# A change to a kernel

A Trainium2 kernel in raw Bass. Each change is traced through the code before it is run; then its result is given, and at the end why.

## The inputs

From the reference program:

~~~python
kernel_name = 'mk_audio_tower_d2_tok_audfeat256_r4_43ecfc'
~~~

The reference program's inputs, by name, type and shape:

~~~text
x: float32 [32, 750, 64]
L0_tok_score_proj: float32 [64, 1]
L0_attn_ln_gamma: float32 [64]
L0_attn_ln_beta: float32 [64]
L0_attn_Wq: float32 [64, 64]
L0_attn_bq: float32 [64]
L0_attn_Wk: float32 [64, 64]
L0_attn_bk: float32 [64]
L0_attn_Wv: float32 [64, 64]
L0_attn_bv: float32 [64]
L0_attn_Wpos: float32 [64, 64]
L0_attn_u_bias: float32 [4, 16]
L0_attn_v_bias: float32 [4, 16]
L0_attn_Wout: float32 [64, 64]
L0_attn_bout: float32 [64]
L0_ffn_gate_w: float32 [64, 8]
L0_ffn_gate_b: float32 [8]
L0_ffn_W1: float32 [8, 64, 128]
L0_ffn_b1: float32 [8, 128]
L0_ffn_W2: float32 [8, 128, 64]
L0_ffn_b2: float32 [8, 64]
L1_attn_x_r: float32 [8, 2048, 64]
L1_attn_y: float32 [8, 2048, 64]
L1_attn_W_in: float32 [64, 64]
L1_attn_b_in: float32 [64]
L1_attn_W_slice: float32 [8, 64]
L1_attn_b_slice: float32 [64]
L1_attn_temperature: float32 [1, 8, 1, 1]
L1_attn_W_q: float32 [8, 8]
L1_attn_b_q: float32 [8]
L1_attn_W_k: float32 [8, 8]
L1_attn_b_k: float32 [8]
L1_attn_W_v: float32 [8, 8]
L1_attn_b_v: float32 [8]
L1_attn_W_out: float32 [64, 64]
L1_attn_b_out: float32 [64]
L1_ffn_hl_w: float32 [4, 16, 64]
L1_ffn_hl_b: float32 [4, 16]
L1_ffn_wq: float32 [4, 4, 16, 16]
L1_ffn_wk: float32 [4, 16, 16]
L1_ffn_wv: float32 [4, 16, 16]
L1_ffn_gate_w: float32 [4, 4, 64]
L1_ffn_gate_b: float32 [4, 4]
L1_ffn_ln_g: float32 [16]
L1_ffn_ln_b: float32 [16]
L1_ffn_fc1_w: float32 [16, 16]
L1_ffn_fc1_b: float32 [16]
L1_ffn_fc2_w: float32 [16, 16]
L1_ffn_fc2_b: float32 [16]
L1_ffn_fnorm_g: float32 [16]
L1_ffn_fnorm_b: float32 [16]
L1_ffn_fgate_w: float32 [4, 64]
~~~

## The kernel

This version passes the check below. Parts that the changes do not touch are left out, as marked.

~~~python
from contextlib import ExitStack
import numpy as np
import concourse.bass as bass
from concourse import mybir
F32 = mybir.dt.float32
BF16 = mybir.dt.bfloat16
ALU = mybir.AluOpType
ACT = mybir.ActivationFunctionType
AX = mybir.AxisListType.X
NB = 32
N_IN = 750
S = N_IN // 2
D = 64
TP = 125
CI = N_IN // TP
NT = S // TP
H0, DH = 4, 16
NE, DE = 8, 128
HS, DS, G = 8, 8, 64
PS = HS // 2
# ... lines 21 to 28 left out
class Pack:
    def __init__(self):
        self.parts, self.at, self.width = [], {}, 0
    def add(self, name, array):
        array = np.asarray(array)
        rows, shape = array.shape[0], array.shape[1:]
        cols = int(np.prod(shape))
        self.at[name] = (rows, self.width, shape)
        self.parts.append(array.reshape(rows, cols))
        self.width += cols
    def build(self, dtype):
        out = np.zeros((128, self.width), dtype)
        at = 0
        for part in self.parts:
            out[:part.shape[0], at:at + part.shape[1]] = part
            at += part.shape[1]
        return out
    def view(self, tile, name):
        rows, at, shape = self.at[name]
# ... lines 48 to 53 left out
def shape_constants():
# ... lines 55 to 72 left out
    last = np.zeros((TP, NT, H0))
# ... lines 74 to 77 left out
    tie = np.zeros((TP, CI, N_IN))
    for t in range(CI):
# ... lines 80 to 87 left out
    pick = np.zeros((96, H0, TP))
    for h in range(H0):
# ... lines 90 to 95 left out
    b.add("earlier", np.tile(np.tril(np.ones((NE, NE)), -1).reshape(1, NE * NE), (TP, 1)))
# ... lines 97 to 110 left out
def weight_layout(w):
# ... lines 112 to 127 left out
    for h in range(H0):
        at = 64 if h % 2 == 0 else 0
# ... lines 130 to 133 left out
    va = z(96, H0, 32)
    va[:, :, :DH] = wv.reshape(96, H0, DH)
# ... lines 136 to 140 left out
    qT = z(DH, H0, 66)
    qT[:, :, :D] = g["Wq"].reshape(D, H0, DH).transpose(2, 1, 0)
    qT[:, :, D] = g["bq"].reshape(H0, DH).T
    qT[:, :, D + 1] = g["v_bias"].T
    posT = g["Wpos"].reshape(D, H0, DH).transpose(2, 1, 0)
# ... lines 146 to 154 left out
    k.add("b2", np.tile(m["b2"], (3, 1)))
# ... lines 156 to 205 left out
    k.add("wposT_swap", posT.reshape(DH, H0, D // 2, 2)[..., ::-1].reshape(DH, H0, D))
# ... lines 207 to 209 left out
        self.sem, self.base, self.n = sem, 0, 0
    def up(self, instruction):
        instruction.then_inc(self.sem, 1)
        self.n += 1
    def wait(self, eng):
        eng.wait_ge(self.sem, self.base + self.n)
    def link(self, eng, instruction):
        self.up(instruction)
        self.wait(eng)
def wait(eng, sem, value):
    if not isinstance(value, int) or value > 0:
        eng.wait_ge(sem, value)
def rounds(eng, step, lags, tally, n, period=2):
    peel = lags + period
    peel += (n - peel) % period
    for t in range(peel):
        if t == peel - period:
            before = tally.n
        step(t, t % period)
    per = tally.n - before
# ... lines 230 to 240 left out
def alive(b, n):
    return not isinstance(b, int) or 0 <= b < n
class Core:
    def __init__(self, nc, ctx, packs, nb):
        self.nc, self.nb = nc, nb
        fpack, bpack, wpack = packs
        self.sb = lambda name, shape, dt=F32: ctx.enter_context(nc.sbuf_tensor(name, shape, dt))
        self.sem = lambda name: nc.alloc_semaphore(name=name)
# ... lines 249 to 254 left out
        self.bank = ctx.enter_context(nc.psum_tensor("psum", [128, 8, 512], F32))
        self.h = self.sb("h_all", [TP, nb, NT * D])
        self.half = self.sb("minus_half", [TP, 4 * NT])
def score_tokens(k, x_dram, fpack_dram, bpack_dram, wpack_dram, s_dram, t):
    nc, nb = k.nc, k.nb
    tiles = nb * CI
    chunk = 4 * CI if nb % 4 == 0 else CI
# ... lines 262 to 269 left out
    with ExitStack() as ctx:
        xs = ctx.enter_context(nc.sbuf_tensor("x_chunks", [TP, 2, chunk, D], F32))
        prod = ctx.enter_context(nc.sbuf_tensor("prod", [TP, chunk, D], F32))
# ... lines 273 to 290 left out
        def _(dve):
# ... lines 292 to 306 left out
            w = W("score_w").rearrange("p (o f) -> p o f", o=1).to_broadcast((TP, chunk, D))
# ... lines 308 to 324 left out
            own.link(dve, nc.vector.tensor_scalar(t.gate[:], t.gate[:], 1.0, None, ALU.add))
            own.link(dve, nc.vector.reciprocal(t.gate[:], t.gate[:]))
            dve.wait_ge(const_loaded, 32)
            for par in range(2):
                for h in range(H0):
# ... lines 330 to 332 left out
            for n in range(2):
                own.up(nc.vector.tensor_copy(t.RW[0:D + 2, n, :], k.bank[0:D + 2, 2 + n, 0:H0 * D]))
        @block.scalar
        def _(act):
            act.wait_ge(scored, 1)
            nc.scalar.activation(t.gate[:], t.score[:], ACT.Exp, scale=-1.0).then_inc(gate_exp, 1)
        @block.tensor
        def _(pe):
            pe.wait_ge(w_loaded, 16)
            for n, name in enumerate(("wposT", "wposT_swap")):
                for h in range(H0):
# ... lines 344 to 351 left out
class SelectAttend:
    def __init__(self, k, ctx):
        nb = k.nb
        sb = lambda name, shape, dt=F32: ctx.enter_context(k.nc.sbuf_tensor(name, shape, dt))
        self.x = sb("x_tokens", [TP, 2, CI, D])
        self.score = sb("score", [TP, nb * CI])
        self.gate = sb("gate", [TP, nb * CI])
        self.s_row = sb("s_row", [TP, 2, N_IN])
        self.s_loc = sb("s_loc", [TP, CI])
# ... lines 361 to 367 stand in the diff
        self.rstd = sb("rstd", [TP, NT])
        self.xn = sb("xn", [TP, NT, 128])
        self.xT = sb("xT", [96, 2, S + 1])
        self.RW = sb("RW", [96, 2, H0 * D])
        self.rot = sb("rot", [128, 4, S])
        self.Q = sb("Q", [128, 2 * H0, 2, S])
        self.K = sb("K", [128, 2, H0, S])
        self.q_tok = sb("q_tok", [TP, NT, D])
        self.v_aug = sb("v_aug", [TP, 2, NT, 128])
        self.v_next = sb("v_next", [TP, 2, NT, D])
        self.qk = sb("qk_next", [TP, NT, D])
        self.s_next = sb("s_next", [TP, NT, H0])
        self.mx = sb("mx", [TP, NT, H0])
# ... lines 381 to 387 stand in the diff
        self.ctx = sb("ctx", [TP, NT, 128])
        self.ctxT = sb("ctxT", [96, S])
    def Qb(self, par):
        return self.Q[:, par * H0:(par + 1) * H0]
def select_attend(k, t, x_dram, s_dram):
    nc, nb, F, B, W, bank = k.nc, k.nb, k.F, k.B, k.W, k.bank
    sem = lambda n: k.sem("a_" + n)
    row_loaded, x_loaded, ranked, hot_ready, gathered, h_copied = map(sem, ("row_loaded", "x_loaded", "ranked", "hot", "gathered", "h_copied"))
    var_ready, rstd_ready, xn_ready, x_turned, xT_ready = map(sem, ("var", "rstd", "xn", "x_turned", "xT"))
    pv_ready, pa_ready = sem("proj_for_dve"), sem("proj_for_act")
    pv_free, pa_free = sem("proj_by_dve"), sem("proj_by_act")
# ... lines 399 to 404 stand in the diff
    def q_unit(it):
        return ((0, 0, 0, TP * (it + 1)), (1, TP * it, TP * (it + 1), TP * (NT - it)))
    def k_unit(jt):
        return ((0, TP * jt, 0, TP * (NT - jt)), (1, 0, TP * (NT - jt), TP * (jt + 1)))
    def rows(h):
# ... lines 410 to 415 stand in the diff
            def step(b, par):
                if alive(b, nb):
                    wait(sp, ranked, (b - 1) * CI)
                    wait(sp, x_loaded, b * 16)
                    wait(sp, row_loaded, b * 16)
                    sp.dma_start(t.s_row[:, par, :], s_row_of(b)).then_inc(row_loaded, 16)
                    sp.dma_start(t.x[:, par], x_dram[bass.ds(b, 1)].rearrange("o (c p) f -> p (o c) f", p=TP)
                                 ).then_inc(x_loaded, 16)
            def s_row_of(b):
                flat = s_dram.rearrange("(b c) p -> b (c p)", c=CI)
                return flat[bass.ds(b, 1), :].to_broadcast((TP, N_IN))
            rounds(sp, step, 3, Tally(own_sp), nb)
        @block.tensor
        def _(pe):
            def project(b, par, third):
# ... lines 431 to 444 left out
                if third < 2:
                    cols = slice(third * 128, (third + 1) * 128)
                    fill(0, [(full(1), t.RW[:, 0, cols], x)])
                    fill(1, [(full(2), W("wck")[:, third, :], x)])
                    fill(0, [(full(0), t.RW[:, 1, cols], x)])
# ... lines 450 to 455 left out
            def scores_for_exp(b, par, n):
                jt, h = units[n]
                if n == 0:
                    pe.wait_ge(maxT_ready, b + 1)
                wait(pe, e_done, b * NU + n - 1)
                out = bank[0:TP, 4 + n % 2, :]
                key = t.K[0:rows(h), par, h, jt * TP:(jt + 1) * TP]
                for part, q0, c0, cols in k_unit(jt):
                    nc.tensor.matmul(out[:, c0:c0 + cols], key, t.Qb(par)[0:rows(h), h, part, q0:q0 + cols],
                                     start=part == 0, stop=False, skip_group_check=True)
                    nc.tensor.matmul(out[:, c0:c0 + cols], B("pick_head")[:, h, :], t.maxT[:, par, q0:q0 + cols],
                                     start=False, stop=False, skip_group_check=True)
                nc.tensor.matmul(out[:, 0:TP], B("ident_b")[0:TP, 0:TP], B("m_low_k"),
                                 start=False, stop=False, skip_group_check=True)
                w = TP if jt == 0 else 2 * TP
                nc.tensor.matmul(out[:, 4 * TP - w:4 * TP], B("ident_b")[0:TP, 0:TP], B("m_up_k")[:, 2 * TP - w:],
                                 start=False, stop=True, skip_group_check=True).then_inc(e_ready, 1)
            def scores_for_max(b, par, n):
                it, h = units[n]
                if n == 0:
                    pe.wait_ge(Q_rows, (b + 1) * 2)
                    pe.wait_ge(pa_free, b * 5 + 5)
                wait(pe, m_free, b * NU + n - 1)
                out = bank[0:TP, 6 + n % 2, :]
                for part, j0, c0, cols in q_unit(it):
                    nc.tensor.matmul(out[:, c0:c0 + cols], t.Qb(par)[0:rows(h), h, part, it * TP:(it + 1) * TP],
                                     t.K[0:rows(h), par, h, j0:j0 + cols],
                                     start=part == 0, stop=False, skip_group_check=True)
                nc.tensor.matmul(out[:, it * TP:(it + 1) * TP], B("ident_b")[0:TP, 0:TP], B("m_low_q"),
                                 start=False, stop=False, skip_group_check=True)
                w = TP if it == NT - 1 else 2 * TP
                c0 = TP * (it + 1)
                nc.tensor.matmul(out[:, c0:c0 + w], B("ident_b")[0:TP, 0:TP], B("m_up_q")[:, 0:w],
# ... lines 489 to 502 stand in the diff
                for it in range(NT):
                    last = nc.tensor.transpose(bank[0:TP, 3, it * 128:(it + 1) * 128],
                                               t.cT[:, it * TP:(it + 1) * TP], F("ident"))
                last.then_inc(ctx_turned, 1)
# ... lines 507 to 518 left out
            def turn_max(b):
                pe.wait_ge(neg_ready, b + 1)
                pe.wait_ge(pa_free, min(5 * b + 9, 5 * nb) if isinstance(b, int) else b * 5 + 9)
                for it in range(NT):
                    last = nc.tensor.matmul(bank[0:96, 2, it * TP:(it + 1) * TP], t.neg_max[:, it, :],
                                            B("ident_b")[0:TP, 0:TP], start=True, stop=True)
# ... lines 525 to 537 stand in the diff
                for it in range(NT):
                    last = nc.tensor.transpose(bank[:, 0, it * TP:(it + 1) * TP], t.xn[:, it, :],
                                               F("ident")[0:TP, 0:TP])
                last.then_inc(x_turned, 1)
            def step(r, par):
# ... lines 543 to 550 left out
                for n in range(NU):
# ... lines 552 to 559 left out
                if alive(b2, nb):
                    weigh_values(b2, par, NU - 2)
                    weigh_values(b2, par, NU - 1)
# ... lines 563 to 566 left out
        def _(dve):
            own = Tally(own_dve)
            def projections(b, par, third):
                n = b * 6
                if third < 2:
                    wait(dve, Q_rows, b * 2 + third)
# ... lines 573 to 588 left out
                own.link(dve, nc.vector.tensor_reduce(flat3(t.s_next[:]), t.qk[:].rearrange("p a (h d) -> p (a h) d", h=H0),
                                                      AX, ALU.add))
                own.up(nc.vector.tensor_tensor(t.s_next[:], t.s_next[:], F("no_next"), ALU.add))
            def maxima(b, n):
# ... lines 593 to 595 left out
                dve.wait_ge(m_ready, b * NU + n + 1)
                nc.vector.tensor_reduce(t.mx[:, it, h:h + 1], bank[0:TP, 6 + n % 2, 0:4 * TP], AX,
                                        ALU.max).then_inc(m_free, 1)
            def negate_max(b):
                dve.wait_ge(m_free, (b + 1) * NU)
                own.link(dve, nc.vector.tensor_tensor(t.mx[:], t.mx[:], t.s_next[:], ALU.max))
                wait(dve, neg_turned, b)
                nc.vector.tensor_scalar(t.neg_max[:, :, 0:H0], t.mx[:], -1.0, None, ALU.mult).then_inc(neg_ready, 1)
                dve.wait_ge(neg_ready, b + 1)
                nc.vector.tensor_tensor(t.s_next[:], t.s_next[:], t.neg_max[:, :, 0:H0], ALU.add).then_inc(snext_ready, 1)
            def take(b, par):
# ... lines 607 to 615 stand in the diff
                wait(dve, ranked, b * CI + c)
                nc.vector.scalar_tensor_tensor(t.counted[:], t.s_row[:, par, :], t.s_loc[:, c:c + 1], B("tie")[:, c, :],
                                               ALU.subtract, ALU.is_ge,
                                               accum_out=t.rank[:, c:c + 1]).then_inc(ranked, 1)
            def one_hot(b):
                wait(dve, gathered, b)
                dve.wait_ge(ranked, (b + 1) * CI)
                for c in range(CI):
                    last = nc.vector.tensor_scalar(t.hot[:, c, :], F("iota"), t.rank[:, c:c + 1], None, ALU.is_equal)
                last.then_inc(hot_ready, 1)
            def divide(b, par):
                dve.wait_ge(enext_ready, b + 1)
                e = t.e_next[:, par, :]
                wide = lambda v: v.rearrange("p (a o) -> p a o", o=1).to_broadcast((TP, NT * H0, DH))
                own.up(nc.vector.tensor_tensor(t.e_v[:], t.v_next[:, par].rearrange("p a (h d) -> p (a h) d", h=H0),
# ... lines 631 to 639 left out
                for it in range(NT):
                    heads = slice(it * H0, (it + 1) * H0)
                    last = nc.vector.tensor_tensor(t.ctx[:, it, 0:D].rearrange("p (h d) -> p h d", h=H0), t.e_v[:, heads, :],
                                                   den[:, heads].rearrange("p (h o) -> p h o", o=1)
                                                   .to_broadcast((TP, H0, DH)), ALU.mult)
# ... lines 645 to 661 left out
            def normalise(b):
# ... lines 663 to 665 left out
                for it in range(NT):
                    last = nc.vector.tensor_scalar(t.xn[:, it, 0:D], t.h_new[:, it * D:(it + 1) * D],
                                                   t.mv[:, it, 0:1], t.rstd[:, it:it + 1], ALU.subtract, ALU.mult)
                last.then_inc(xn_ready, 1)
            def step(r, par):
# ... lines 671 to 680 left out
                for n in range(NU):
                    if alive(b1, nb):
                        maxima(b1, n)
                    if alive(r, nb):
                        if n < CI:
                            count(r, par, n)
                        if n == CI:
                            one_hot(r)
# ... lines 689 to 696 left out
        def _(act):
            def projections(b, par, third):
                n = b * 5
                if third == 0:
                    wait(act, e_ready, (b - 1) * NU)
                if third < 2:
                    for i in range(2):
                        act.wait_ge(pa_ready, n + 2 * third + i + 1)
                        for h in (2 * third, 2 * third + 1):
                            at = D if h % 2 == 0 else 0
                            src = bank[at:at + 32, 2, 0:S]
                            if i == 0:
                                last = nc.scalar.copy(t.K[at:at + 32, par, h, :], src)
                            else:
                                last = nc.scalar.copy(t.Qb(par)[at:at + 32, h, :, :],
                                                      src.rearrange("p (o q) -> p o q", o=1).to_broadcast((32, 2, S)))
# ... lines 713 to 727 stand in the diff
                act.wait_ge(ctxT_turned, b + 1)
                wait(act, out_ready, b)
                nc.scalar.copy(t.ctxT[0:D, :], bank[0:D, 3, 0:S]).then_inc(ctxT_ready, 1)
            def keep_max(b, par):
                act.wait_ge(neg_turned, b + 1)
                wait(act, e_ready, (b - 1) * NU)
                nc.scalar.copy(t.maxT[:, par, :], bank[0:96, 2, 0:S]).then_inc(maxT_ready, 1)
            def weigh_next(b, par):
                act.wait_ge(snext_ready, b + 1)
# ... lines 737 to 742 stand in the diff
                nc.scalar.activation(t.xT[0:D, par, 0:S], bank[0:D, 0, 0:S], ACT.Identity, bias=W("beta"),
                                     scale=W("gamma")).then_inc(xT_ready, 1)
            def step(r, par):
                b1, b2, b3 = r - 1, r - 2, r - 3
                if alive(b3, nb):
                    keep_context(b3)
                for third in range(3):
                    if alive(b1, nb):
                        projections(b1, 1 - par, third)
                    if third == 0 and alive(b2, nb):
                        weigh_next(b2, par)
                    if third == 1:
                        if alive(b3, nb):
# ... lines 756 to 764 stand in the diff
        @block.gpsimd
        def _(pool):
            own = Tally(own_pool)
            def rotations(b, par):
                wait(pool, e_ready, (b - 1) * NU)
                for p in range(2):
                    pool.wait_ge(pv_free, b * 6 + 2 * p + 2)
                    for h in (2 * p, 2 * p + 1):
                        at = 0 if h % 2 == 0 else D
                        for part, cols in ((0, S), (1, S - 1)):
                            a = t.rot[at:at + D, 2 * part, 0:cols]
# ... lines 776 to 781 stand in the diff
                own.link(pool, nc.gpsimd.tensor_tensor(t.rstd[:], t.rstd[:], F("eps_eps")[:, 0:NT], ALU.add))
                nc.gpsimd.tensor_tensor(t.rstd[:], t.rstd[:], k.half[:, 0:NT], ALU.pow).then_inc(rstd_ready, 1)
            def step(r, par):
# ... lines 785 to 790 stand in the diff
    def __init__(self, k, ctx, phase, bank=0, slots=2):
        nc = k.nc
        self.bank = k.bank[:, bank]
        sb = lambda name, shape, dt=F32: ctx.enter_context(nc.sbuf_tensor(phase + name, shape, dt))
        sem = lambda n: k.sem(phase + n)
# ... lines 796 to 811 left out
        for it in range(NT):
# ... lines 813 to 816 left out
        for it in range(NT):
# ... lines 818 to 825 left out
    def apply(self, dve, b):
# ... lines 827 to 830 left out
        for it in range(NT):
            last = nc.vector.tensor_scalar(self.xn[:, it, 0:D], self.h[:, it * D:(it + 1) * D], self.mv[:, it, 0:1],
                                           self.rstd[:, it:it + 1], ALU.subtract, ALU.mult)
# ... lines 834 to 837 left out
        for it in range(NT):
# ... lines 839 to 841 left out
    def keep(self, act, b, par, users):
# ... lines 843 to 846 left out
        nc.scalar.copy(self.xT[0:D, par, :], self.bank[0:D, 0:S]).then_inc(self.kept, 1)
def experts(k):
    nc, nb, F, B, W, bank = k.nc, k.nb, k.F, k.B, k.W, k.bank
    with ExitStack() as ctx:
        sb = lambda name, shape, dt=F32: ctx.enter_context(nc.sbuf_tensor("x_" + name, shape, dt))
        sem = lambda n: k.sem("x_" + n)
# ... lines 853 to 855 left out
        ahead, same = sb("ahead", [TP, NT, NE, NE], BF16), sb("same", [TP, NT, NE, NE], BF16)
# ... lines 857 to 865 left out
        own_x = [Tally(sem("own" + n)) for n in ("pe", "act", "pool")]
# ... lines 867 to 869 left out
        def _(pe):
            pe.wait_ge(cleared, 1)
            def up(b, par, e):
                n = b * NE + e
                if e == 0:
                    pe.wait_ge(cw_kept, b + 1)
                wait(pe, gelu_done, n - 1)
                nc.tensor.matmul(bank[:, 2 + e % 2, 0:S], W("w1")[:, e, :], norm.xT[:, par, :], start=True,
                                 stop=True).then_inc(hid_ready, 1)
                wait(pe, weighed, n - 1)
                nc.tensor.matmul(bank[:, 4 + e % 2, 0:S], B("pick_expert")[:, e, :], partsT[:, par, :], start=True,
                                 stop=True).then_inc(spread, 1)
            def go_down(b, e):
# ... lines 883 to 887 left out
                nc.tensor.matmul(bank[at:at + D, 6, 0:S], W("w2")[:, e, :], hidw[:, e % 2, :], start=e < 2,
                                 stop=e >= NE - 2, skip_group_check=True).then_inc(down, 1)
            def gate(b, par):
# ... lines 891 to 902 left out
            def finish(b, par):
                pe.wait_ge(y_kept, b + 1)
                wait(pe, added, b)
                for it in range(NT):
                    cols = slice(it * TP, (it + 1) * TP)
                    nc.tensor.matmul(bank[0:TP, 7, it * D:(it + 1) * D], yT[:, cols], F("two_halves"), start=True,
                                     stop=False, skip_group_check=True)
                    last = nc.tensor.matmul(bank[0:TP, 7, it * D:(it + 1) * D], partsTf[:, par, cols], W("b2"),
                                            start=False, stop=True, skip_group_check=True)
                last.then_inc(out_ready, 1)
            def step(r, par):
                b1, b2, b3 = r - 1, r - 2, r - 3
                for e in range(NE):
# ... lines 916 to 921 left out
                    if alive(r, nb):
# ... lines 923 to 925 left out
                        if e == 4:
                            gate(r, par)
                    if alive(b1, nb) and e == 7:
                        pe.wait_ge(norm.kept, min(r + 1, nb) if isinstance(r, int) else r + 1)
# ... lines 930 to 934 left out
        def _(act):
# ... lines 936 to 940 left out
            def keep_weights(b, par):
                act.wait_ge(cw_turned, b + 1)
                wait(act, spread, (b - 2) * NE)
                nc.scalar.copy(partsT[0:3 * NE, par, :], bank[0:3 * NE, 0, 0:S])
                wait(act, out_ready, b - 2)
                nc.scalar.copy(partsTf[:, par, :], bank[0:3 * NE, 0, 0:S]).then_inc(cw_kept, 1)
            def step(r, par):
# ... lines 948 to 955 left out
                if alive(b2, nb):
                    act.wait_ge(down, b2 * NE + NE)
                    wait(act, out_ready, b2)
                    nc.scalar.copy(yT[:], bank[:, 6, 0:S]).then_inc(y_kept, 1)
            rounds(act, step, 2, own_x[1], nb, 3)
        @block.vector
        def _(dve):
# ... lines 963 to 973 left out
            over_e = lambda a: a.rearrange("p (t o) -> p t o", o=1).to_broadcast((TP, NT, NE))
            def shift(b):
# ... lines 976 to 979 left out
                nc.vector.tensor_tensor(v3(shifted[:]), v3(lg), over_e(top[:]), ALU.subtract).then_inc(shift_ready, 1)
            CHOOSE = 3
            def choose(b, third):
                if third == 0:
# ... lines 984 to 987 left out
                    other = prob[:].rearrange("p (t o e) -> p t o e", t=NT, o=1).to_broadcast((TP, NT, NE, NE))
                    mine = prob[:].rearrange("p (t e o) -> p t e o", t=NT, o=1).to_broadcast((TP, NT, NE, NE))
                    own.up(nc.vector.tensor_tensor(same[:], other, mine, ALU.is_equal))
                    own.up(nc.vector.tensor_tensor(ahead[:], other, mine, ALU.is_gt))
                if third == 1:
                    own.wait(dve)
                    early = B("earlier").rearrange("p (o e) -> p o e", o=1).to_broadcast((TP, NT, NE * NE))
# ... lines 995 to 998 left out
                if third == 2:
# ... lines 1000 to 1004 left out
                    own.link(dve, nc.vector.tensor_tensor(rest[:], cw[:], parts[:, :, 0:NE], ALU.subtract))
                    own.link(dve, nc.vector.tensor_copy(parts[:, :, NE:2 * NE], rest[:]))
                    nc.vector.tensor_tensor(parts[:, :, 2 * NE:], rest[:], parts[:, :, NE:2 * NE],
                                            ALU.subtract).then_inc(cw_ready, 1)
# ... lines 1009 to 1037 left out
def slices(k):
    nc, nb, F, W, bank = k.nc, k.nb, k.F, k.W, k.bank
    R = HS * DS1
    with ExitStack() as ctx:
        sb = lambda name, shape, dt=F32: ctx.enter_context(nc.sbuf_tensor("s_" + name, shape, dt))
        sem = lambda n: k.sem("s_" + n)
# ... lines 1044 to 1046 left out
        E, ET = sb("E", [TP, NT, HS * G]), sb("ET", [128, 2, PS, S])
# ... lines 1048 to 1062 left out
        own_x = [Tally(sem("own" + n)) for n in ("pe", "act", "pool")]
# ... lines 1064 to 1066 left out
        def _(pe):
# ... lines 1068 to 1084 left out
            def turn_weights(b, p):
                pe.wait_ge(e_done, b + 1)
                wait(pe, eT_done, b * PS + p - 1)
                for it in range(NT):
                    last = nc.tensor.transpose(bank[:, 6 + p % 2, it * TP:(it + 1) * TP], E[:, it, p * 128:(p + 1) * 128],
                                               F("ident")[0:TP, 0:TP])
                last.then_inc(g_ready, 1)
            def gather_slices(b):
                pe.wait_ge(tin_ready, b + 1)
                flat = tin[:].rearrange("p (t h) d -> p t (h d)", t=NT)
                for p in range(PS):
                    for it in range(NT):
                        last = nc.tensor.matmul(bank[:, 1, p * 2 * DS1:(p + 1) * 2 * DS1],
                                                E[:, it, p * 128:(p + 1) * 128],
# ... lines 1099 to 1126 left out
            def spread(b, par):
                pe.wait_ge(OB_ready, b + 1)
                for p in range(PS):
                    last = nc.tensor.matmul(bank[32 * p:32 * p + 32, 0, 0:S], OB[:, p, :], ET[:, par, p, :], start=True,
                                            stop=True, skip_group_check=True)
# ... lines 1132 to 1138 left out
            def project_out(b):
                pe.wait_ge(att_ready, b + 1)
                for it in range(NT):
                    out = bank[0:TP, 0, it * D:(it + 1) * D]
                    nc.tensor.matmul(out, attT[:, it * TP:(it + 1) * TP], W("w_out_s"), start=True, stop=False,
                                     skip_group_check=True)
                    last = nc.tensor.matmul(out, norm.xT[D:D + 1, 0, it * TP:(it + 1) * TP], W("b_out_s")[D:D + 1, :],
                                            start=False, stop=True, skip_group_check=True)
                last.then_inc(res_ready, 1)
            def step(r, par):
                b1, b2, b3 = r - 1, r - 2, r - 3
                one_, two, three = alive(b1, nb), alive(b2, nb), alive(b3, nb)
                if three:
                    pe.wait_ge(norm.kept, min(r, nb) if isinstance(r, int) else r)
                    pe.wait_ge(rT_kept, min(r - 1, nb) if isinstance(r, int) else r - 1)
# ... lines 1154 to 1182 left out
        def _(act):
            def exps(b):
                act.wait_ge(sh_ready, (b + 1) * NT)
                wait(act, sl_ready, b)
                nc.scalar.activation(E[:], shifted[:], ACT.Exp).then_inc(e_done, 1)
            def keep_weights(b, par, p):
                act.wait_ge(g_ready, b * PS + p + 1)
                wait(act, out_ready, b - 1)
                nc.scalar.copy(ET[:, par, p, :], bank[:, 6 + p % 2, 0:S]).then_inc(eT_done, 1)
            def keep_projected(b):
                act.wait_ge(kqv_ready, b + 1)
                wait(act, o_ready, b)
                nc.scalar.copy(kq[:], bank[0:R, 5, 0:128])
                nc.scalar.copy(vals[:], bank[:, 5, 128:128 + PS * DS]).then_inc(kq_kept, 1)
            def attention_exps(b):
                act.wait_ge(shA_ready, b + 1)
                wait(act, OB_ready, b)
                for hh in range(2):
                    rows = slice(hh * G, (hh + 1) * G)
                    last = nc.scalar.activation(EA[rows, :, rows], shA[rows], ACT.Exp)
                last.then_inc(eA_done, 1)
            def step(r, par):
# ... lines 1205 to 1214 left out
                if two:
                    act.wait_ge(eA_turned, b2 + 1)
                    wait(act, o_ready, b2)
                    nc.scalar.copy(EAT[:], bank[:, 5, :]).then_inc(eAT_kept, 1)
                if one_:
# ... lines 1220 to 1223 left out
                    nc.scalar.copy(rT[:, 1 - par, :], bank[:, 0, 0:S]).then_inc(rT_kept, 1)
# ... lines 1225 to 1228 left out
        def _(dve):
# ... lines 1230 to 1243 left out
            own.up(nc.vector.tensor_tensor(WL[0:D + 1].rearrange("p (h g) -> p h g", h=HS),
                                           bank[0:D + 1, 6, :].rearrange("p (h g) -> p h g", h=HS),
                                           rtemp[0:D + 1].rearrange("p (h o) -> p h o", o=1)
                                           .to_broadcast((D + 1, HS, G)), ALU.mult))
            nc.vector.tensor_tensor(MB[:], bank[0:R, 7, 0:R], F("slice_block"), ALU.mult).then_inc(folded_kept, 1)
            nc.vector.memset(norm.carry[:], 0.0).then_inc(set_up, 1)
            def less_max(b, it):
# ... lines 1251 to 1255 left out
                nc.vector.tensor_tensor(by_head(shifted[:, it, :]), by_head(bank[0:TP, 2 + it, :]),
                                        own_top.rearrange("p (h o) -> p h o", o=1).to_broadcast((TP, HS, G)),
                                        ALU.subtract).then_inc(sh_ready, 1)
            def divide(b):
                dve.wait_ge(e_done, b + 1)
                own.link(dve, nc.vector.tensor_reduce(sumv[:], E[:].rearrange("p t (h g) -> p (t h) g", h=HS), AX, ALU.add))
# ... lines 1262 to 1266 left out
                nc.vector.tensor_tensor(tin[:, :, 0:DS], bank[0:TP, 1, 0:NT * D].rearrange("p (a d) -> p a d", d=DS),
                                        r.to_broadcast((TP, NT * HS, DS)), ALU.mult)
                nc.vector.tensor_copy(tin[:, :, DS:DS1], r).then_inc(tin_ready, 1)
                wait(dve, r_turned, b)
                for it in range(NT):
                    last = nc.vector.tensor_copy(
                        rwide[:, it, :].rearrange("p (q c) -> p q c", q=PS)[:, :, 0:2 * DS].rearrange("p q (h d) -> p q h d", h=2),
                        rsum[:, it * HS:(it + 1) * HS].rearrange("p (q h o) -> p q h o", q=PS, o=1)
                        .to_broadcast((TP, PS, 2, DS)))
                last.then_inc(rwide_ready, 1)
            def slice_tokens(b):
# ... lines 1278 to 1285 left out
                for hh in range(2):
                    rows, cols = slice(hh * G, (hh + 1) * G), slice(hh * DS1, hh * DS1 + DS)
                    last = nc.vector.tensor_tensor(owned[rows, :, cols], sl[rows, :, cols],
                                                   rnorm[rows, :].rearrange("p (a o) -> p a o", o=1)
                                                   .to_broadcast((G, PS, DS)), ALU.mult)
                last.then_inc(tok_ready, 1)
            def turned_tokens(b):
# ... lines 1293 to 1300 left out
                nc.vector.tensor_tensor(keys[:], F("own_pair"), bothT[:].rearrange("p (o g) -> p o g", o=1)
                                        .to_broadcast((R, PS, G)), ALU.mult).then_inc(keys_ready, 1)
            def shift(b):
# ... lines 1304 to 1307 left out
                nc.vector.tensor_tensor(shA[:], sc, topA[:].rearrange("p (a o) -> p a o", o=1)
                                        .to_broadcast((128, PS, G)), ALU.subtract).then_inc(shA_ready, 1)
            def attended(b):
# ... lines 1311 to 1316 left out
                for hh in range(2):
                    rows = slice(hh * G, (hh + 1) * G)
                    last = nc.vector.tensor_tensor(OB[rows, :, hh * DS:(hh + 1) * DS], o[rows],
                                                   sumA[rows, :].rearrange("p (a o) -> p a o", o=1)
                                                   .to_broadcast((G, PS, DS)), ALU.mult)
# ... lines 1322 to 1365 left out
    nc, W, bank = k.nc, k.W, k.bank
# ... lines 1367 to 1398 left out
def query_experts(k, res, qk_dram, out):
    nc, nb, F, B, W, bank = k.nc, k.nb, k.F, k.B, k.W, k.bank
    units = [(0, (h,), 3 * TP) for h in range(HE)] + [(1, (0, 1), 2 * TP), (1, (2, 3), 2 * TP), (2, (0, 1, 2, 3), TP)]
    UE = len(units)
    LAG = 4
    NU = EE * UE
# ... lines 1405 to 1407 left out
    with ExitStack() as ctx:
        sb = lambda name, shape, dt=F32: ctx.enter_context(nc.sbuf_tensor("qe_" + name, shape, dt))
        sem = lambda n: k.sem("q_" + n)
# ... lines 1411 to 1416 left out
        v_aug, nz = sb("v_aug", [TP, 3, NT, 128]), sb("nz", [128, 3, S])
        top, neg, maxT = sb("top", [TP, NT, QE]), sb("neg", [TP, NT, QE], BF16), sb("maxT", [QE, S], BF16)
        E, cT = sb("E", [TP, 4, 512]), sb("cT", [128, EE, S])
# ... lines 1420 to 1445 left out
        own_x = [Tally(sem("own" + n)) for n in ("pe", "act", "sp")]
        block = ctx.enter_context(nc.Block())
        steps = {i * (NU + LAG) // 30: i for i in range(30)}
# ... lines 1449 to 1451 left out
        def _(sp):
            rows_of = qk_dram.rearrange("(a d) p i s -> p d a i s", d=DH2)
            keys_of = qk_dram.rearrange("(h a d) p i s -> a p i d h s", a=2, d=DH2)
            def stack(b, par):
                wait(sp, e_ready, (b - 2) * NU)
# ... lines 1457 to 1465 left out
            def step(r, par):
# ... lines 1467 to 1469 left out
                if alive(b, nb):
                    sp.wait_ge(h_ready, (b + 1) * 16)
                    wait(sp, stored, b * 16)
                    sp.dma_start(out[bass.ds(b, 1)].rearrange("o (c p) f -> p (o c) f", p=TP),
# ... lines 1474 to 1477 left out
        def _(pe):
# ... lines 1479 to 1499 left out
            def mask(out, heads, cols, at, name):
                out = out[:, 0:len(heads) * cols].rearrange("p (i c) -> p i c", c=cols)[:, :, at:at + TP]
                rhs = B(name).rearrange("p (o c) -> p o c", o=1).to_broadcast((TP, len(heads), TP))
                return nc.tensor.matmul(out, B("ident_b")[0:TP, 0:TP], rhs, start=False, stop=True, skip_group_check=True)
            def scores_for_max(b, par, n):
                e, u = divmod(n, UE)
                back, heads, cols = units[u]
                it = NT - 1 - back
                out = bank[0:TP, 6 + n % 2, :]
                wait(pe, m_read, b * NU + n - 1)
                for i, h in enumerate(heads):
                    nc.tensor.matmul(out[:, i * cols:(i + 1) * cols], Q[0:RS, par, h * EE + e, it * TP:(it + 1) * TP],
                                     K[0:RS, par, h, 0:cols], start=i == 0, stop=False, skip_group_check=True)
                mask(out, heads, cols, cols - TP, "m_low_q").then_inc(m_ready, 1)
            def scores_for_exp(b, par, n):
                e, u = divmod(n, UE)
                jt, heads, cols = units[u]
# ... lines 1517 to 1519 left out
                wait(pe, e_done, b * NU + n - 1)
# ... lines 1521 to 1523 left out
                mask(out, heads, cols, 0, "m_low_k").then_inc(e_ready, 1)
            def weigh_values(b, par, n):
                e, u = divmod(n, UE)
                jt, heads, cols = units[u]
                pe.wait_ge(e_done, b * NU + n + 1)
# ... lines 1529 to 1535 left out
            def turn_max(b):
                pe.wait_ge(neg_ready, b + 1)
                pe.wait_ge(nz_done, min(b + 2, nb) if isinstance(b, int) else b + 2)
# ... lines 1539 to 1606 left out
        def _(act):
            def first_part(b, i):
                act.wait_ge(p_ready, b * (NP + 1) + i + 1)
                if i == 0:
                    wait(act, parts_stored, b * 16)
                nc.scalar.copy(parts[:, 0, i, :], bank[:, 1, 0:S]).then_inc(hi_done, 1)
            def keep_values(b, par):
                act.wait_ge(p_ready, (b + 1) * (NP + 1))
                wait(act, v_done, (b - 2) * NU)
                nc.scalar.copy(flat3(v_aug[:, par]), bank[0:TP, 1, 0:NT * 128]).then_inc(v_kept, 1)
            def exponentials(b, n):
                _, heads, cols = units[n % UE]
                act.wait_ge(e_ready, b * NU + n + 1)
                wait(act, v_done, b * NU + n - 3)
                used = slice(0, len(heads) * cols)
                nc.scalar.activation(E[:, n % 4, used], bank[0:TP, 4 + n % 2, used], ACT.Exp).then_inc(e_done, 1)
            def tail(b, n):
# ... lines 1624 to 1629 left out
                if n == 4:
                    act.wait_ge(g_ready, b + 1)
                    nc.scalar.activation(flat3(gex[:]), flat3(gl[:]), ACT.Exp).then_inc(gex_done, 1)
# ... lines 1633 to 1635 left out
                if n == 14:
                    act.wait_ge(fx_turned, b + 1)
                    wait(act, h1T_ready, b)
                    nc.scalar.copy(fxT[0:D, :], bank[0:D, 3, 0:S]).then_inc(fxT_kept, 1)
# ... lines 1640 to 1642 left out
                if n == 25:
                    act.wait_ge(fo_turned, b + 1)
                    wait(act, fl_ready, b)
                    nc.scalar.copy(foT[:], bank[0:D, 3, 0:S]).then_inc(foT_kept, 1)
                if n == 27:
                    act.wait_ge(fs_ready, b + 1)
                    nc.scalar.activation(fl[:], fl[:], ACT.Exp).then_inc(fex_done, 1)
            def step(r, par):
                b1, b2, b3 = r - 1, r - 2, r - 3
                for n in range(NU + LAG):
                    if alive(b2, nb):
                        if n == 1:
                            act.wait_ge(neg_turned, b2 + 1)
                            wait(act, max_stacked, b2 * 16)
                            nc.scalar.copy(maxT[:], bank[0:QE, 1, 0:S]).then_inc(maxT_kept, 1)
# ... lines 1658 to 1674 left out
        def _(dve):
# ... lines 1676 to 1697 left out
            def maxima(b, n):
                e, u = divmod(n, UE)
                back, heads, cols = units[u]
# ... lines 1701 to 1703 left out
                dve.wait_ge(m_ready, b * NU + n + 1)
# ... lines 1705 to 1707 left out
            def negate_max(b):
                dve.wait_ge(m_read, (b + 1) * NU)
# ... lines 1710 to 1726 left out
            def tail(b, par, n):
# ... lines 1728 to 1735 left out
                if n == 4:
# ... lines 1737 to 1741 left out
                    nc.vector.tensor_tensor(heads, heads, gtop[:].rearrange("p (a o) -> p a o", o=1)
                                            .to_broadcast((TP, NT * HE, EE)), ALU.subtract).then_inc(g_ready, 1)
# ... lines 1744 to 1787 left out
                if n == 27:
# ... lines 1789 to 1791 left out
                    nc.vector.tensor_tensor(fl[:].rearrange("p (t h) -> p t h", t=NT), lg,
                                            fs[:].rearrange("p (t o) -> p t o", o=1).to_broadcast((TP, NT, HE)),
                                            ALU.subtract).then_inc(fs_ready, 1)
# ... lines 1795 to 1811 left out
            def leave_rest(b, i):
                dve.wait_ge(hi_done, b * NP + i + 1)
                wait(dve, parts_done, (b - 1) * NP + i + 1)
                nc.vector.tensor_tensor(rest[:, i, :], bank[:, 1, 0:S], parts[:, 0, i, :],
                                        ALU.subtract).then_inc(rest_ready, 1)
# ... lines 1817 to 1841 left out
            def keep_context(b, par, e):
                dve.wait_ge(v_done, b * NU + UE * (e + 1))
# ... lines 1844 to 1847 left out
        def _(pool):
            own = Tally(own_pool)
            def other_parts(b, i):
                pool.wait_ge(rest_ready, b * NP + i + 1)
                own.link(pool, nc.gpsimd.tensor_tensor(parts[:, 1, i, :], rest[:, i, :], zeros[:], ALU.add))
                nc.gpsimd.tensor_tensor(parts[:, 2, i, :], rest[:, i, :], parts[:, 1, i, :],
                                        ALU.subtract).then_inc(parts_done, 1)
# ... lines 1855 to 1903 left out
    nb = x.shape[0]
# ... lines 1905 to 1910 left out
~~~

## The check

Each version is built for the chip and then run in the instruction-level simulator with its race detector on. The run must end, and the outputs must be finite and agree with the reference within bounds. A version can fail by a data race, a semaphore race, a deadlock, NaN or inf, wrong values, a read of memory that it has not written, or a refusal by the build. The simulator fills memory that was never written with NaN and refuses most reads of bytes that still belong to an earlier tile.

## Change 1, to the kernel above

~~~diff
--- before.py
+++ after.py
@@ -361,7 +361,9 @@
         self.xg = sb("x_gated", [TP, CI, D])
         self.counted = sb("counted", [TP, N_IN], BF16)
         self.rank = sb("rank", [TP, CI])
-        self.hot = sb("one_hot", [TP, CI, S])
+        self.hot = sb("one_hot", [TP, CI, S], BF16)
+        self.x3 = sb("x_three", [TP, CI, 3, D], BF16)
+        self.x_rest = sb("x_left", [TP, CI, D])
         self.h_new = sb("h_new", [TP, NT * D])
         self.stats = sb("stats", [TP, NT, 6])
         self.mv = sb("mean_var", [TP, NT, 2])
@@ -381,7 +383,7 @@
         self.neg_max = sb("neg_max", [TP, NT, 96], BF16)
         self.maxT = sb("maxT", [96, 2, S], BF16)
         self.e_next = sb("e_next", [TP, 2, NT * H0])
-        self.E = sb("E", [TP, 4, 4 * TP])
+        self.E = sb("E", [TP, 8, 4 * TP])
         self.cT = sb("cT", [128, S])
         self.e_v = sb("e_v", [TP, NT * H0, DH])
         self.den = sb("den", [TP, NT, H0])
@@ -399,6 +401,7 @@
     Q_rows = sem("Q_rows")
     m_ready, m_free, e_ready, e_done, pv_done = map(sem, ("m_ready", "m_free", "e_ready", "e_done", "pv_done"))
     neg_ready, neg_turned, maxT_ready, snext_ready, enext_ready = map(sem, ("neg", "neg_turned", "maxT", "snext", "enext"))
+    xg_ready, x_first, x_split = sem("x_gated"), sem("x_first"), sem("x_split")
     cT_ready, ctx_turned, ctx_ready, ctxT_turned, ctxT_ready, out_ready, out_added = map(
         sem, ("cT", "c_turned", "ctx", "ctx_turned", "ctxT", "out", "out_added"))
     own_dve, own_act, own_pool, own_pe, own_sp = map(sem, ("own_dve", "own_act", "own_pool", "own_pe", "own_sp"))
@@ -410,6 +413,9 @@
         return 96 if h % 2 == 0 else 128
     units = [(tile, h) for tile in range(NT) for h in range(H0)]
     NU = len(units)
+    def slot_free(b, n):
+        before = n - 8 if n >= 8 else (n + 8 if n < NU - 8 else n) - NU
+        return b * NT + before // H0 + 1
     with nc.Block() as block:
         @block.sync
         def _(sp):
@@ -489,14 +495,18 @@
                                  start=False, stop=True, skip_group_check=True).then_inc(m_ready, 1)
             def weigh_values(b, par, n):
                 jt, h = units[n]
+                if h < H0 - 1:
+                    return
                 pe.wait_ge(e_done, b * NU + n + 1)
-                if n == 0:
+                if jt == 0:
                     wait(pe, out_added, b)
                 for part, q0, c0, cols in k_unit(jt):
-                    last = nc.tensor.matmul(bank[32 * h:32 * h + 32, 3, q0:q0 + cols],
-                                            t.v_aug[:, par, jt, 32 * h:32 * h + 32], t.E[:, n % 4, c0:c0 + cols],
-                                            start=(jt == 0 and part == 0), stop=(jt == NT - 1 and part == 1),
-                                            skip_group_check=True)
+                    for g in range(H0):
+                        last = nc.tensor.matmul(bank[32 * g:32 * g + 32, 3, q0:q0 + cols],
+                                                t.v_aug[:, par, jt, 32 * g:32 * g + 32],
+                                                t.E[:, (jt * H0 + g) % 8, c0:c0 + cols],
+                                                start=(jt == 0 and part == 0), stop=(jt == NT - 1 and part == 1),
+                                                skip_group_check=True)
                 last.then_inc(pv_done, 1)
             def turn_context(b):
                 pe.wait_ge(cT_ready, b + 1)
@@ -525,13 +535,15 @@
                 last.then_inc(neg_turned, 1)
             def gather(b):
                 pe.wait_ge(hot_ready, b + 1)
+                pe.wait_ge(x_split, b + 1)
                 wait(pe, xT_ready, b)
                 wait(pe, pv_free, b * 6)
                 for it in range(NT):
                     for c in range(CI):
-                        last = nc.tensor.matmul(bank[0:TP, 0, it * D:(it + 1) * D],
-                                                t.hot[:, c, it * TP:(it + 1) * TP], t.xg[:, c, :],
-                                                start=c == 0, stop=c == CI - 1)
+                        for i in range(3):
+                            last = nc.tensor.matmul(bank[0:TP, 0, it * D:(it + 1) * D],
+                                                    t.hot[:, c, it * TP:(it + 1) * TP], t.x3[:, c, i, :],
+                                                    start=c == 0 and i == 0, stop=c == CI - 1 and i == 2)
                 last.then_inc(gathered, 1)
             def turn_tokens(b):
                 pe.wait_ge(xn_ready, b + 1)
@@ -607,9 +619,9 @@
                 own.up(nc.vector.tensor_scalar(t.s_loc[:], t.score[:, bass.ds(b * CI, CI)], 1.0, None, ALU.mult))
                 wait(dve, gathered, b)
                 dve.wait_ge(x_loaded, (b + 1) * 16)
-                own.up(nc.vector.tensor_tensor(t.xg[:], t.x[:, par],
-                                               t.gate[:, bass.ds(b * CI, CI)].rearrange("p (c o) -> p c o", o=1)
-                                               .to_broadcast((TP, CI, D)), ALU.mult))
+                nc.vector.tensor_tensor(t.xg[:], t.x[:, par],
+                                        t.gate[:, bass.ds(b * CI, CI)].rearrange("p (c o) -> p c o", o=1)
+                                        .to_broadcast((TP, CI, D)), ALU.mult).then_inc(xg_ready, 1)
                 own.wait(dve)
                 dve.wait_ge(row_loaded, (b + 1) * 16)
             def count(b, par, c):
@@ -713,15 +725,15 @@
                         last.then_inc(pa_free, 1)
                     return
                 act.wait_ge(pa_ready, n + 5)
-                wait(act, pv_done, (b - 1) * NU)
+                wait(act, pv_done, (b - 1) * NT)
                 nc.scalar.copy(flat3(t.v_aug[:, par]), bank[0:TP, 2, 0:NT * 128]).then_inc(pa_free, 1)
             def exponentials(b, n):
                 act.wait_ge(e_ready, b * NU + n + 1)
-                wait(act, pv_done, b * NU + n - 3)
-                nc.scalar.activation(t.E[:, n % 4], bank[0:TP, 4 + n % 2, 0:4 * TP], ACT.Exp,
+                wait(act, pv_done, slot_free(b, n))
+                nc.scalar.activation(t.E[:, n % 8], bank[0:TP, 4 + n % 2, 0:4 * TP], ACT.Exp,
                                      scale=float(D) ** -0.5).then_inc(e_done, 1)
             def keep_context(b):
-                act.wait_ge(pv_done, (b + 1) * NU)
+                act.wait_ge(pv_done, (b + 1) * NT)
                 wait(act, ctx_turned, b)
                 nc.scalar.copy(t.cT[:], bank[:, 3, 0:S]).then_inc(cT_ready, 1)
             def keep_divided(b):
@@ -737,6 +749,9 @@
                 wait(act, out_added, b - 1)
                 nc.scalar.activation(t.e_next[:, par, :], flat3(t.s_next[:]), ACT.Exp,
                                      scale=float(D) ** -0.5).then_inc(enext_ready, 1)
+            def first_part(b):
+                act.wait_ge(xg_ready, b + 1)
+                nc.scalar.copy(t.x3[:, :, 0, :], t.xg[:]).then_inc(x_first, 1)
             def receive(b, par):
                 act.wait_ge(x_turned, b + 1)
                 wait(act, pv_ready, (b - 1) * 6)
@@ -756,9 +771,11 @@
                             keep_divided(b3)
                         if alive(b2, nb):
                             keep_max(b2, par)
-                if alive(b2, nb):
-                    for n in range(NU):
+                for n in range(NU):
+                    if alive(b2, nb):
                         exponentials(b2, n)
+                    if alive(r, nb) and n == 1:
+                        first_part(r)
                 if alive(r, nb):
                     receive(r, par)
             rounds(act, step, 3, Tally(own_act), nb)
@@ -776,6 +793,12 @@
                             c = t.rot[at:at + D, 2 * part + 1, 0:cols]
                             last = nc.gpsimd.tensor_tensor(t.Qb(par)[at:at + D, h, part, 0:cols], a, c, ALU.add)
                     last.then_inc(Q_rows, 1)
+            def other_parts(b):
+                pool.wait_ge(x_first, b + 1)
+                own.up(nc.gpsimd.tensor_tensor(t.x_rest[:], t.xg[:], t.x3[:, :, 0, :], ALU.subtract))
+                own.link(pool, nc.gpsimd.tensor_tensor(t.x3[:, :, 1, :], t.xg[:], t.x3[:, :, 0, :], ALU.subtract))
+                nc.gpsimd.tensor_tensor(t.x3[:, :, 2, :], t.x_rest[:], t.x3[:, :, 1, :],
+                                        ALU.subtract).then_inc(x_split, 1)
             def normalise(b):
                 pool.wait_ge(var_ready, b + 1)
                 own.link(pool, nc.gpsimd.tensor_tensor(t.rstd[:], t.mv[:, :, 1], F("one_eps")[:, 0:NT], ALU.mult))
@@ -785,6 +808,7 @@
                 if alive(r - 1, nb):
                     rotations(r - 1, 1 - par)
                 if alive(r, nb):
+                    other_parts(r)
                     normalise(r)
             rounds(pool, step, 3, own, nb)
 class Norm:
~~~

### Trace

1. The diff, hunk by hunk.
- `hot` becomes BF16; new `x3` [125,6,3,64] BF16 and `x_rest` [125,6,64] F32.
- `E` grows from 4 to 8 slots.
- New semaphores `xg_ready`, `x_first`, `x_split`.
- New `slot_free(b, n)`.
- `weigh_values` acts only at h=3, runs four heads into bank 3, and raises `pv_done` once per jt.
- `gather` waits on `x_split` and multiplies `hot` by three `x3` parts into bank 0.
- `take`: the `xg` write raises `xg_ready` instead of `own`.
- ACT: `pv_done` waits rescaled to NT; `E` slot is `n % 8`.
- ACT `first_part` writes `x3[:,:,0]`, called at n==1.
- Pool `other_parts` writes `x_rest`, `x3[:,:,1]`, `x3[:,:,2]`, called before `normalise`.

2. Constants. CI=6, NT=3, NU=12. `pv_done` now rises 3 per batch, at n=3, 7, 11. After batch b, tile jt, it holds 3b+jt+1. `keep_context` waits (b+1)·3, the end of batch b. The `v_aug` copy waits (b-1)·3, the end of batch b-2, the last reader of that parity. Both counts agree with the new rate.

3. Does `slot_free` protect `E`? The unit n writes slot n%8, and the reader uses `(jt * H0 + g) % 8`, the same slot. Units 0–3 use slots 0–3, 4–7 use 4–7, 8–11 use 0–3.
- n=0..3: before = n+8-12 = -4..-1, floor division gives -1, value 3b. The previous user is jt=2 of b-1, done at 3(b-1)+3 = 3b. Correct.
- n=4..7: before = n-12 = -8..-5, floor gives -2, value 3b-1. The previous user is jt=1 of b-1, done at 3(b-1)+2 = 3b-1. Correct.
- n=8..11: before = 0..3, value 3b+1, jt=0 of b. Correct.
For b=0 the values 0 and -1 are skipped by `wait`, and 1 is waited. For b=31 the values are 93, 92, 94. n is a Python integer, so the floor is taken at build time. On the read side, `pe.wait_ge(e_done, b * NU + n + 1)` at n=3, 7, 11 covers all four exponentials of the tile.

4. Can PE and ACT block on `pv_done`? The tail of PE's step calls `weigh_values` for NU-2 and NU-1, which points to a lag of two inside the loop; the loop lines 552 to 559 are left out. With that lag, weigh(3) is issued near n=5 and needs `e_done` 12b+4, which needs only scores 0..3. exp(8) waits for weigh(3), and `scores_for_exp(10)` waits for exp(8); weigh(3) is issued earlier. No cycle forms here. The `out_added` wait moves from n=0 to n=3, still ahead of the first write to bank 3.

5. Does the reordered accumulation in bank 3 hold? jt=0, part 0 covers q 0..375 with `start=True` for each g, on partitions 32g..32g+32. The Trainium skill, PSUM — Partial Sum Buffer, states that the first matmul clears bits per bank and quadrant, and that groups in different quadrants are independent. Each head keeps its own order: jt0 part 0, jt0 part 1 (q 0..125, adds), then later tiles. All four use rows 0..125, so they are column tiles and not differing row tiles. The sums are unchanged.

6. `gather` operands and values. `hot` holds 0 or 1, exact in bf16; `x3` is bf16, so both operands match, and the output is fp32 PSUM. Each `it` group opens at c=0, i=0 and closes at c=5, i=2 before the next opens; the next start clears bits only. The parts: x0=bf16(xg), rest=xg-x0, x1=bf16(rest), x2=bf16(rest-x1). The sum carries about 24 bits. GpSimd touches SBUF only.

7. Who writes `x3` before `gather(b)` reads it? `xg_ready` b+1 → `first_part` → `x_first` → `other_parts` → `x_split` b+1 → PE. Inside Pool, `own.up` on `x_rest` and `own.link` on part 1 make the wait cover both before part 2 reads them. `Tally.wait` uses `base + n`, and `rounds` measures `per` itself (2 more per trip).

8. Write after read on the new buffers. `take(b)` has `wait(dve, gathered, b)` before writing `xg`. gathered b follows `x_split` b, which follows Pool's and ACT's reads of `xg` for b-1, through the `own` wait and `x_first`. The write of `x3[:,:,0]` for b follows `xg_ready` b+1, hence `gathered` b, so PE's reads of b-1 are finished. `x_rest` and parts 1 and 2 inherit the same chain through `x_first`.

9. The removed `own.up` on the `xg` write. Before, `own.wait(dve)` guaranteed that the read of `t.x[:, par]` had completed. SP overwrites `x[:, par]` for b after `wait(sp, ranked, (b - 1) * CI)`, the end of the counts of b-2. Does the read of `x` in `take(b-2)` still precede that? `own.wait(dve)` in `take` no longer covers it. What remains is that the counts are later instructions on the same queue, and the PSUM page calls VectorE's queue strict FIFO. Trainium skill, VectorE: DVE Perf Modes, warns of same-engine read-after-write; here the access is a read of `x`, consumed before the later counts finish. A second chain through `gathered` b-1 reaches DVE only after `ranked` (b-1)·6, so it does not help SP. The order therefore rests on in-order execution on DVE together with SP's wait on `ranked`. `s_loc` is still covered by `own.wait(dve)`.

10. Does the longer path to `gather` close a cycle? `first_part(r)` sits after exp(b2, 1), which needs `scores_for_exp(1)` and `pv_done` 3·b2, both early. It blocks ACT until `take(r)` has run. `take(r)` must precede `count(r, par, 0)` at n=0 of DVE's loop, so it is near the start of DVE's step; it needs `gathered` r, from the previous round, and `x_loaded`, whose load waits for `ranked` (r-1)·6, from the round before that. DVE's projections ahead of it wait on PE projections and `Q_rows`, from Pool's `rotations`, which precede `other_parts`. `gather(r)` needs `hot_ready`, raised at DVE n=6 after maxima 6, so PE issues it after scores up to about n=6; exp(0), exp(1) come well before. Pool's `normalise(r)` follows `gather(r)` and comes after `other_parts(r)`. For r=0, 1, b2 is dead and `first_part` still runs in the loop. The exact DVE and PE orders are left out.

11. Space per partition. `hot` 9000 → 4500 bytes (-4500); `x3` +2304; `x_rest` +1536; `E` 8000 → 16000 (+8000). Net +7340. The visible tiles sum to about 110 KB with `h` (24576), `Q` (24000) and `K` (12000); the pack widths are left out, so no total can be formed.

12. Weighing. The counts, slots, PSUM flags and values all close. No fault is certain on the printed lines. The riskiest new accesses are the `E` overwrite, closed by `wait(act, pv_done, slot_free(b, n))`, and SP's refill of `t.x`, closed by `wait(sp, ranked, (b - 1) * CI)` together with DVE's queue order. If that order is not counted as ordering, a data race on `x` would be met first; an SBUF refusal is the lesser risk. The forecast is a pass.

Verdict before the run: it passes the check (chance of passing: 66 in 100).

### Result

The version failed with a data race.

~~~text
RaceCondition: Serialization hazard (Pool instruction with Q7 core 0 reading SBUF partitions 64-79 then Pool instruction with Q7 core 4 reading SBUF partitions 64-79): the earlier instruction is Pool instruction #19 and engine Pool is only synchronized with Pool instructions through #15 when the current instruction issues; two Q7 cores both reading, or both writing, the same 16 SBUF partitions at the same time can corrupt data and hang the Pool engine (seen on trn2 hardware). Make the Pool engine wait for the earlier instruction's completion before it issues the current one.
Earlier instruction:
I-4556 :  PL TensorTensor out=[dt.float32@Q_set+386625:[[6000, 64], [1, 374]]] in=[dt.float32@rot_set+96750:[[1500, 64], [1, 374]], dt.float32@rot_set+97125:[[1500, 64], [1, 374]]] op=AluOpType.add  update:S[a_Q_rows]++1
Current instruction:
I-4558 :  PL TensorTensor wait:S[a_x_first]>=2 out=[dt.float32@x_left_set:[[384, 125], [1, 384]]] in=[dt.float32@x_gated_set:[[384, 125], [1, 384]], dt.bfloat16@x_three_set:[[1152, 125], [192, 6], [1, 64]]] op=AluOpType.subtract  update:S[a_own_pool]++1
~~~

## Trying a fix

Instruction #19 is I-4556, the last add of `rotations(0)`: its operands start at partition 64, so Q7 core 0 reads partitions 64-79. I-4558 is the first subtract of `other_parts(1)`, over partitions 0-124, where core 4 reads 64-79. Its wait, `x_first` >= 2, orders Pool only through #15, likely the end of the p=0 adds. The change's call `other_parts(r)`, put ahead of `normalise(r)`, set this off: `normalise` waits on `var_ready`, which the gather chain raises later. Pool must see #19 complete. Each batch raises `Q_rows` twice, the second time on its last add, so when `other_parts(b)` starts, `rotations(b - 1)` owes 2b. A wait there covers every round; b=0 needs none. The return to `rotations` is already ordered through `rstd_ready`, the token turn and `pv_free`.

~~~diff
--- before.py
+++ after.py
@@ -795,4 +795,5 @@
                     last.then_inc(Q_rows, 1)
             def other_parts(b):
+                wait(pool, Q_rows, b * 2)
                 pool.wait_ge(x_first, b + 1)
                 own.up(nc.gpsimd.tensor_tensor(t.x_rest[:], t.xg[:], t.x3[:, :, 0, :], ALU.subtract))
~~~

The wait for 2b counts the increment on the last add of `rotations(b - 1)`, so all eight adds are finished before a full-height subtract starts. Those adds are already issued, so Pool cannot block itself, and later increments come from Pool after the wait. No space or tally changes. The remaining risk is a second fault in later batches, in `E` or in the orders of the left-out loops; a pass is likely. Chance of passing: 85 in 100.

The patched version passed the check.

The run confirms that waiting for the last add of `rotations` clears the hazard; the patched version was not run on a chip. The patch cures the fault and gives up only the overlap of those adds with the first subtract. That `var_ready` comes from the gather chain, and that the return to `rotations` "is already ordered", both rest on left-out lines and are guesses.

## Why change 1 failed

Two Q7 cores must not both read, or both write, the same 16 SBUF partitions at once, whatever the tensors; the rule comes from the message. The Trainium skill, GPSIMD Engine Reference, says consecutive Pool instructions are no barrier between cores.

Before the change, `var_ready` likely descended from `pe.wait_ge(Q_rows, (b + 1) * 2)` through `m_ready`, `hot_ready` and `gathered`.

On trn2 the clash has been seen to corrupt data and hang the engine; whether the cores meet depends on timing.

The trace in hindsight. No step examined the Pool instruction just ahead of the new code. On Pool, step 7 looked only at the `own.up` and `own.link` of `other_parts`. Step 10 noted "Pool's `rotations`, which precede `other_parts`" for deadlock alone. Neither asked whether neighbours on Pool that touch different tensors need a wait.

The start partitions were there to compare: `at = 0 if h % 2 == 0 else D` in `rotations`, against whole tiles in `other_parts`. For b=1, no printed wait ties `first_part`, at `n == 1`, to `Q_rows` 2b. Lines are left out, so step 12's "No fault is certain on the printed lines" can stand. Its ranking of the `E` overwrite and the refill of `t.x` as the riskiest new accesses is false, since the pair on Pool was the one that failed, and so is its forecast of a pass.

The slot values of step 3 and the net +7340 bytes of step 11 recount correctly. Step 11's "about 110 KB" does not: the tiles of `SelectAttend` with `h` and `minus_half` come to 125,888 bytes per partition. Step 7's "2 more per trip" is also wrong: `other_parts` raises the tally by 2 per step, and `per` spans `period=2` steps, so it grows by 4. Neither slip bears on the failure. Step 9's reliance on DVE's queue order for SP's refill of `t.x` is unchanged in the patched version, and the check accepts it.

To carry over. When a GpSimd instruction is inserted, compare the start partitions of its inputs with those of the inputs of the GpSimd instructions before and after it, and do the same for the outputs. Where they differ and the ranges overlap, check that the waits on Pool up to the later instruction reach the earlier one's completion, even if the two share no tensor.
